# Diagonal correction moved from TensorE to GpSimd and VectorE, and the four-engine pipeline rotated so the transposes and their splits run one trip early

A Trainium2 kernel in raw Bass, reviewed for correctness before it was run.

## The reference

~~~python
import numpy as np
import jax
import jax.numpy as jnp
def _softmax(x, axis=-1):
    return jax.nn.softmax(x, axis=axis)
def _gelu(x):
    return jax.nn.gelu(x, approximate=True)
def _silu(x):
    return jax.nn.silu(x)
def _sigmoid(x):
    return jax.nn.sigmoid(x)
def _layernorm(x, axis=-1, eps=1e-05):
    m = jnp.mean(x, axis=axis, keepdims=True)
    v = jnp.var(x, axis=axis, keepdims=True)
    return (x - m) / jnp.sqrt(v + eps)
def _scatter_add(tgt, idx, src, axis=0):
    return tgt.at[idx].add(src)
def _segment_sum(src, seg, n):
    return jax.ops.segment_sum(src, seg, n)
kernel_name = 'mk_macaron_d1_jaxref_r8_429532'
def setup_inputs(seed: int=0):
    np.random.seed(seed)
    _w = jnp.asarray
    def _L0_attn_setup():
        import jax, jax.numpy as jnp
        import numpy as np
        B, S, D = (8, 256, 128)
        def _forward(x, W_qkv, b_qkv, W_vconv):
            b, s, d = x.shape
            qkv = x @ W_qkv + b_qkv
            q, k, v = jnp.split(qkv, 3, axis=-1)
            scores = jnp.einsum('bid,bjd->bij', q, k) * (1.0 / np.sqrt(d))
            mask = jnp.tril(jnp.ones((s, s), bool))
            scores = jnp.where(mask, scores, -jnp.inf)
            A = jax.nn.softmax(scores, axis=-1)
            w0, w1, w2 = (W_vconv[:, 0], W_vconv[:, 1], W_vconv[:, 2])
            v_prev = jnp.pad(v, ((0, 0), (1, 0), (0, 0)))[:, :s]
            v_next = jnp.pad(v, ((0, 0), (0, 1), (0, 0)))[:, 1:]
            C = w0 * v_prev + w1 * v + w2 * v_next
            out = jnp.einsum('bij,bjc->bic', A, C)
            diagA = jnp.diagonal(A, axis1=1, axis2=2)
            out = out - diagA[:, :, None] * (w2 * v_next)
            return out
        key = jax.random.key(seed)
        k0, k1, k2, k3 = jax.random.split(key, 4)
        x = jax.random.normal(k0, (B, S, D), jnp.float32)
        W_qkv = jax.random.normal(k1, (D, 3 * D), jnp.float32) * (1.0 / np.sqrt(D))
        b_qkv = jax.random.normal(k2, (3 * D,), jnp.float32) * 0.02
        W_vconv = jax.random.normal(k3, (D, 3), jnp.float32) * 0.02
        return {'x': x, 'W_qkv': W_qkv, 'b_qkv': b_qkv, 'W_vconv': W_vconv}
    _L0_attn_in = _L0_attn_setup()
    def _L0_ffn_setup():
        import jax, jax.numpy as jnp
        import numpy as np
        import math
        D_IN = 128
        FEATURES = (512, 512, 128)
        BATCH, SEQ = (8, 256)
        def _conn_dense(kernel_bool, x):
            w = jnp.where(kernel_bool, jnp.float32(1.0), jnp.float32(-1.0))
            return x @ w
        key = jax.random.key(seed)
        kx, kk0, kk1, kk2 = jax.random.split(key, 4)
        x = jax.random.normal(kx, (BATCH, SEQ, D_IN), dtype=jnp.float32)
        k0 = jax.random.randint(kk0, (2 * D_IN, FEATURES[0]), 0, 2).astype(jnp.bool_)
        k1 = jax.random.randint(kk1, (FEATURES[0], FEATURES[1]), 0, 2).astype(jnp.bool_)
        k2 = jax.random.randint(kk2, (FEATURES[1], FEATURES[2]), 0, 2).astype(jnp.bool_)
        s0 = jnp.asarray(1.0 / math.sqrt(2 * D_IN), dtype=jnp.float32)
        s1 = jnp.asarray(1.0 / math.sqrt(FEATURES[0]), dtype=jnp.float32)
        s2 = jnp.asarray(1.0 / math.sqrt(FEATURES[1]), dtype=jnp.float32)
        return {'x': x, 'k0': k0, 'k1': k1, 'k2': k2, 's0': s0, 's1': s1, 's2': s2}
    _L0_ffn_in = _L0_ffn_setup()
    _d = {'L0_attn_x': _L0_attn_in['x'], 'L0_attn_W_qkv': _L0_attn_in['W_qkv'], 'L0_attn_b_qkv': _L0_attn_in['b_qkv'], 'L0_attn_W_vconv': _L0_attn_in['W_vconv'], 'L0_ffn_k0': _L0_ffn_in['k0'], 'L0_ffn_k1': _L0_ffn_in['k1'], 'L0_ffn_k2': _L0_ffn_in['k2'], 'L0_ffn_s0': _L0_ffn_in['s0'], 'L0_ffn_s1': _L0_ffn_in['s1'], 'L0_ffn_s2': _L0_ffn_in['s2']}
    _x0 = _d['L0_attn_x']
    _d['L0_attn_x'] = jax.random.normal(jax.random.fold_in(jax.random.key(seed), 1), (8, 256, 128), dtype=_x0.dtype)
    del _x0
    return _d
def reference(L0_attn_x, L0_attn_W_qkv, L0_attn_b_qkv, L0_attn_W_vconv, L0_ffn_k0, L0_ffn_k1, L0_ffn_k2, L0_ffn_s0, L0_ffn_s1, L0_ffn_s2):
    def _L0_attn_ref(x, W_qkv, b_qkv, W_vconv):
        import jax, jax.numpy as jnp
        import numpy as np
        B, S, D = (8, 256, 128)
        def _forward(x, W_qkv, b_qkv, W_vconv):
            b, s, d = x.shape
            qkv = x @ W_qkv + b_qkv
            q, k, v = jnp.split(qkv, 3, axis=-1)
            scores = jnp.einsum('bid,bjd->bij', q, k) * (1.0 / np.sqrt(d))
            mask = jnp.tril(jnp.ones((s, s), bool))
            scores = jnp.where(mask, scores, -jnp.inf)
            A = jax.nn.softmax(scores, axis=-1)
            w0, w1, w2 = (W_vconv[:, 0], W_vconv[:, 1], W_vconv[:, 2])
            v_prev = jnp.pad(v, ((0, 0), (1, 0), (0, 0)))[:, :s]
            v_next = jnp.pad(v, ((0, 0), (0, 1), (0, 0)))[:, 1:]
            C = w0 * v_prev + w1 * v + w2 * v_next
            out = jnp.einsum('bij,bjc->bic', A, C)
            diagA = jnp.diagonal(A, axis1=1, axis2=2)
            out = out - diagA[:, :, None] * (w2 * v_next)
            return out
        return _forward(x, W_qkv, b_qkv, W_vconv)
    def _L0_ffn_ref(x, k0, k1, k2, s0, s1, s2):
        import jax, jax.numpy as jnp
        import numpy as np
        import math
        D_IN = 128
        FEATURES = (512, 512, 128)
        BATCH, SEQ = (8, 256)
        def _conn_dense(kernel_bool, x):
            w = jnp.where(kernel_bool, jnp.float32(1.0), jnp.float32(-1.0))
            return x @ w
        h = jnp.concatenate([x, -x], axis=-1)
        h = s0 * _conn_dense(k0, h)
        h = jax.nn.relu(h) * 2
        h = s1 * _conn_dense(k1, h)
        h = jax.nn.relu(h) * 2
        h = s2 * _conn_dense(k2, h)
        return h
    x = L0_attn_x
    x = x + 0.5 * _L0_ffn_ref(_layernorm(x, axis=-1), L0_ffn_k0, L0_ffn_k1, L0_ffn_k2, L0_ffn_s0, L0_ffn_s1, L0_ffn_s2)
    x = x + _L0_attn_ref(_layernorm(x, axis=-1), L0_attn_W_qkv, L0_attn_b_qkv, L0_attn_W_vconv)
    x = x + 0.5 * _L0_ffn_ref(_layernorm(x, axis=-1), L0_ffn_k0, L0_ffn_k1, L0_ffn_k2, L0_ffn_s0, L0_ffn_s1, L0_ffn_s2)
    return x
_drawn_inputs = setup_inputs
def setup_inputs(seed=0):
    import zlib
    import numpy as np
    out = dict(_drawn_inputs(seed))
    spreads = {}
    factors = {'L0_attn_W_qkv': 5.759, 'L0_attn_b_qkv': 8.0, 'L0_attn_W_vconv': 5.351}
    for name, (base, spread) in spreads.items():
        noise = np.random.default_rng([zlib.crc32(name.encode()), seed]).standard_normal(out[name].shape)
        drawn = base * np.exp(spread * noise) if base else spread * noise
        out[name] = jnp.asarray(drawn.astype(out[name].dtype))
    for name, factor in factors.items():
        out[name] = (out[name] * factor).astype(out[name].dtype)
    return out
~~~

## The kernel before

This version passed the check below.

~~~python
from contextlib import ExitStack
import concourse.bass as bass
from concourse import mybir
ALU = mybir.AluOpType
ACT = mybir.ActivationFunctionType
AX_X = mybir.AxisListType.X
F32 = mybir.dt.float32
F16 = mybir.dt.float16
BF16 = mybir.dt.bfloat16
U8 = mybir.dt.uint8
P = 128
LN_EPS = 1e-5
MASKED = -1e30
FFN1, FFN2, ATTN = 0, 1, 2
XN_SCALE = 2.0 ** 6
W1_SCALE = 2.0 ** -7
def macaron_kernel(nc, x, w_qkv, b_qkv, w_vconv, k0, k1, k2, s0, s1, s2, out):
    B, S, D = x.shape
    F = k1.shape[0]
    T = S // P
    FB = F // P
    HALF = FB // 2
    assert D == P and T == 2 and FB == 4 and k0.shape[0] == 2 * D and B > 4
    ATTN_SCALE = float(D) ** -0.5
    FINAL_SCALE = 0.5 * 2.0 * 2.0 * 2.0 / (XN_SCALE * W1_SCALE)
    with ExitStack() as ctx:
        def sb(name, shape, dt):
            return ctx.enter_context(nc.sbuf_tensor(name, shape, dt))
        def bank(name, count=1):
            return ctx.enter_context(nc.psum_tensor(name, [P, count, 512], F32))
        def sem(name):
            return ctx.enter_context(nc.semaphore(name))
        x_sb = sb("x_sb", [P, B, T, D], F32)
        k0_u8 = sb("k0_u8", [P, 2, F], U8)
        k1_u8 = sb("k1_u8", [P, FB, F], U8)
        k2_u8 = sb("k2_u8", [P, FB, D], U8)
        w0_diff = sb("w0_diff", [P, F], F16)
        w0 = sb("w0", [P, F], F16)
        w1 = sb("w1", [P, FB, F], F16)
        w2 = sb("w2", [P, FB, D], F16)
        wqkv = sb("wqkv", [P, 3, D], F32)
        bqkv = sb("bqkv", [P, 3], F32)
        wconv = sb("wconv", [P, 3], F32)
        neg_w2conv = sb("neg_w2conv", [P, 1], F32)
        s_cols = sb("s_cols", [P, 3], F32)
        s_pos = sb("s_pos", [P, 2], F32)
        s_neg = sb("s_neg", [P, 2], F32)
        s_sign = sb("s_sign", [P, 2], F32)
        s_abs = sb("s_abs", [P, 2], F32)
        w1_mul = sb("w1_mul", [P, 1], F32)
        w1_add = sb("w1_add", [P, 1], F32)
        ffn_fac_a = sb("ffn_fac_a", [P, 1], F32)
        ffn_fac = sb("ffn_fac", [P, 1], F32)
        zeros = sb("zeros", [P, P], F32)
        ident = sb("ident", [P, P], F32)
        ident_bf = sb("ident_bf", [P, P], BF16)
        mask_bf = sb("mask_bf", [P, P], BF16)
        neg_half = sb("neg_half", [P, T], F32)
        eps = sb("eps", [P, T], F32)
        ln_stats = [sb(f"ln_stats{k}", [P, T, 6], F32) for k in range(3)]
        ln_mv = [sb(f"ln_mv{k}", [P, T, 2], F32) for k in range(3)]
        ln_var = [sb(f"ln_var{k}", [P, T], F32) for k in range(3)]
        ln_rstd = [sb(f"ln_rstd{k}", [P, T], F32) for k in range(3)]
        xn = [sb(f"xn{k}", [P, T, D], F32) for k in range(3)]
        xt_hi = [sb(f"xt_hi{k}", [P, S], F16) for k in range(2)]
        xt_lo = [sb(f"xt_lo{k}", [P, S], F16) for k in range(2)]
        h1_hi = [sb(f"h1_hi{k}", [P, FB, S], F16) for k in range(2)]
        h1_lo = [sb(f"h1_lo{k}", [P, FB, S], F16) for k in range(2)]
        h2_hi = [sb(f"h2_hi{k}", [P, FB, S], F16) for k in range(2)]
        h2_lo = [sb(f"h2_lo{k}", [P, FB, S], F16) for k in range(2)]
        xt_attn = sb("xt_attn", [P, S], F32)
        q_t = sb("q_t", [P, S], F32)
        k_t = sb("k_t", [P, S], F32)
        v_t = sb("v_t", [P, S + 2], F32)
        next_t = sb("next_t", [P, S], F32)
        mid_t = sb("mid_t", [P, S], F32)
        prev_t = sb("prev_t", [P, S], F32)
        pm_t = sb("pm_t", [P, S], F32)
        conv_t = sb("conv_t", [P, S], F32)
        conv_next = sb("conv_next", [P, 2 * T, D], F32)
        neg_max = sb("neg_max", [P, T], F32)
        prob = sb("prob", [P, 3, P], F32)
        prob_sum = sb("prob_sum", [P, T], F32)
        prob_inv = sb("prob_inv", [P, T], F32)
        prob_t = sb("prob_t", [P, 3, P], F32)
        prob_diag = sb("prob_diag", [P, T, P], F32)
        ps_l1 = bank("ps_l1", 2)
        ps_l2 = bank("ps_l2", 2)
        ps_xt = bank("ps_xt")
        ps_l3 = bank("ps_l3")
        ps_a = bank("ps_a")
        ps_b = bank("ps_b")
        s_loaded = sem("s_loaded")
        k0_loaded, k1_loaded, k2_loaded = sem("k0_loaded"), sem("k1_loaded"), sem("k2_loaded")
        wqkv_loaded, attn_small_loaded = sem("wqkv_loaded"), sem("attn_small_loaded")
        X_PARTS = [(0, 1), (1, 2), (2, 4), (4, B)]
        x_loaded = [sem(f"x_loaded{i}") for i in range(len(X_PARTS))]
        stored = sem("stored")
        consts_step = sem("consts_step")
        consts_ready = sem("consts_ready")
        scal_step = sem("scal_step")
        scal_ready = sem("scal_ready")
        fac_ready = sem("fac_ready")
        w0_step, w0_ready, w1_ready, w2_ready = sem("w0_step"), sem("w0_ready"), sem("w1_ready"), sem("w2_ready")
        stats_done = [sem(f"stats_done{k}") for k in range(3)]
        mv_done = [sem(f"mv_done{k}") for k in range(3)]
        var_done = [sem(f"var_done{k}") for k in range(3)]
        rstd_done = [sem(f"rstd_done{k}") for k in range(3)]
        xn_ready = [sem(f"xn_ready{k}") for k in range(3)]
        xt_done = [sem(f"xt_done{k}") for k in range(3)]
        xt_hi_ready = [sem(f"xt_hi_ready{k}") for k in range(2)]
        xt_lo_ready = [sem(f"xt_lo_ready{k}") for k in range(2)]
        l1_done = [sem(f"l1_done{k}") for k in range(2)]
        h1_hi_ready = [sem(f"h1_hi_ready{k}") for k in range(2)]
        h1_lo_ready = [sem(f"h1_lo_ready{k}") for k in range(2)]
        l2_done = [sem(f"l2_done{k}") for k in range(2)]
        h2_hi_ready = [sem(f"h2_hi_ready{k}") for k in range(2)]
        h2_lo_ready = [sem(f"h2_lo_ready{k}") for k in range(2)]
        l3_done = [sem(f"l3_done{k}") for k in range(2)]
        res_done = [sem(f"res_done{k}") for k in range(3)]
        xt_attn_ready = sem("xt_attn_ready")
        q_done, kv_done = sem("q_done"), sem("kv_done")
        q_ready, k_ready, v_ready = sem("q_ready"), sem("k_ready"), sem("v_ready")
        taps_done = sem("taps_done")
        pm_done = sem("pm_done")
        conv_ready = sem("conv_ready")
        scores_done = sem("scores_done")
        max_ready = sem("max_ready")
        probs_ready = sem("probs_ready")
        diag_ready = sem("diag_ready")
        inv_ready = sem("inv_ready")
        conv_next_done, conv_next_ready = sem("conv_next_done"), sem("conv_next_ready")
        prob_t_done, prob_t_ready = sem("prob_t_done"), sem("prob_t_ready")
        attn_out_done = sem("attn_out_done")
        ATTN_LAG, FFN2_LAG, L3_LAG = 1, 2, 3
        ITERS = B + L3_LAG
        LOOP_FROM, LOOP_TO = L3_LAG, B - 1
        def iterations(engine, body):
            for t in range(LOOP_FROM):
                body(t, lambda b: 0 <= b < B)
            with engine.Fori(LOOP_FROM, LOOP_TO) as t:
                body(t, lambda b: True)
            for t in range(LOOP_TO, ITERS):
                body(t, lambda b: 0 <= b < B)
        block = ctx.enter_context(nc.Block())
        @block.sync
        def _(sp):
            def load_x(part):
                a, z = X_PARTS[part]
                sp.dma_start(x_sb[:, a:z], x[a:z].rearrange("b (t p) d -> p b t d", p=P)).then_inc(x_loaded[part], 16)
            load_x(0)
            sp.dma_start(k0_u8[:], k0.rearrange("(c p) f -> p c f", p=P)).then_inc(k0_loaded, 16)
            sp.dma_start(wqkv[:], w_qkv.rearrange("p (c d) -> p c d", c=3)).then_inc(wqkv_loaded, 16)
            for part in range(1, len(X_PARTS)):
                load_x(part)
            with sp.Fori(0, B) as b:
                sp.wait_ge(res_done[FFN2], b + 1)
                sp.dma_start(out[b].rearrange("(t p) d -> p t d", p=P), x_sb[:, b]).then_inc(stored, 16)
            sp.wait_ge(stored, 16 * B)
        @block.gpsimd
        def _(pool):
            pool.dma_start(bqkv[:], b_qkv).then_inc(attn_small_loaded, 16)
            pool.dma_start(wconv[:], w_vconv).then_inc(attn_small_loaded, 16)
            nc.gpsimd.memset(zeros[:], 0.0).then_inc(consts_step, 1)
            nc.gpsimd.memset(neg_half[:], -0.5).then_inc(consts_step, 1)
            nc.gpsimd.memset(v_t[:, 0:1], 0.0).then_inc(consts_step, 1)
            nc.gpsimd.memset(v_t[:, S + 1:S + 2], 0.0).then_inc(consts_step, 1)
            nc.gpsimd.memset(eps[:], LN_EPS).then_inc(consts_step, 1)
            pool.wait_ge(consts_step, 5)
            nc.gpsimd.affine_select(out=ident[:], in_=zeros[:], compare_op=ALU.not_equal, fill=1.0, base=0,
                                    pattern=[[-1, P]], channel_multiplier=1).then_inc(consts_ready, 1)
            nc.gpsimd.affine_select(out=ident_bf[:], in_=zeros[:], compare_op=ALU.not_equal, fill=1.0, base=0,
                                    pattern=[[-1, P]], channel_multiplier=1).then_inc(consts_ready, 1)
            nc.gpsimd.affine_select(out=mask_bf[:], in_=zeros[:], compare_op=ALU.is_ge, fill=MASKED, base=0,
                                    pattern=[[-1, P]], channel_multiplier=1).then_inc(consts_ready, 1)
            def rstd(k, b):
                pool.wait_ge(mv_done[k], T * (b + 1))
                nc.gpsimd.tensor_tensor(ln_var[k][:], ln_mv[k][:, :, 1], eps[:], ALU.add).then_inc(var_done[k], 1)
                pool.wait_ge(var_done[k], b + 1)
                nc.gpsimd.tensor_tensor(ln_rstd[k][:], ln_var[k][:], neg_half[:], ALU.pow).then_inc(rstd_done[k], 1)
            def conv_values(b):
                pool.wait_ge(v_ready, b + 1)
                for tap, (dst, w) in enumerate(((prev_t, wconv[:, 0:1]), (mid_t, wconv[:, 1:2]), (next_t, neg_w2conv[:]))):
                    nc.gpsimd.tensor_tensor(dst[:], v_t[:, tap:tap + S], w.to_broadcast([P, S]), ALU.mult).then_inc(taps_done, 1)
                pool.wait_ge(taps_done, 3 * (b + 1))
                nc.gpsimd.tensor_tensor(pm_t[:], prev_t[:], mid_t[:], ALU.add).then_inc(pm_done, 1)
                pool.wait_ge(pm_done, b + 1)
                nc.gpsimd.tensor_tensor(conv_t[:], pm_t[:], next_t[:], ALU.subtract).then_inc(conv_ready, 1)
            def diagonal(b):
                pool.wait_ge(probs_ready, T * (b + 1))
                for i in range(T):
                    last = nc.gpsimd.tensor_tensor(prob_diag[:, i], prob[:, 2 * i], ident[:], ALU.mult)
                last.then_inc(diag_ready, 1)
            def body(t, live):
                if live(t - ATTN_LAG):
                    conv_values(t - ATTN_LAG)
                if live(t + 1):
                    rstd(FFN1, t + 1)
                if live(t - ATTN_LAG):
                    diagonal(t - ATTN_LAG)
                if live(t):
                    rstd(ATTN, t)
                if live(t - ATTN_LAG):
                    rstd(FFN2, t - ATTN_LAG)
            pool.wait_ge(attn_small_loaded, 32)
            nc.gpsimd.tensor_scalar(neg_w2conv[:], wconv[:, 2:3], -1.0, 1.0, ALU.mult, ALU.mult).then_inc(consts_step, 1)
            pool.wait_ge(consts_step, 6)
            rstd(FFN1, 0)
            iterations(pool, body)
        @block.scalar
        def _(act):
            for i, s in enumerate((s0, s1, s2)):
                act.dma_start(s_cols[:, i:i + 1], s.partition_broadcast(P)).then_inc(s_loaded, 16)
            act.dma_start(k1_u8[:], k1.rearrange("(c p) f -> p c f", p=P)).then_inc(k1_loaded, 16)
            act.dma_start(k2_u8[:], k2.rearrange("(c p) f -> p c f", p=P)).then_inc(k2_loaded, 16)
            def split_hi_xt(k, b):
                act.wait_ge(xt_done[k], b + 1)
                nc.scalar.activation(xt_hi[k][:], ps_xt[:, 0, 0:S], ACT.Copy, scale=XN_SCALE).then_inc(xt_hi_ready[k], 1)
            def split_hi(k, b, half, done, ps, hi, ready):
                act.wait_ge(done[k], 2 * b + half + 1)
                nc.scalar.activation(hi[k][:, HALF * half:HALF * half + HALF], ps[:, half], ACT.Relu).then_inc(ready[k], 1)
            def h1_hi_half(k, b, half):
                split_hi(k, b, half, l1_done, ps_l1, h1_hi, h1_hi_ready)
            def h2_hi_half(k, b, half):
                split_hi(k, b, half, l2_done, ps_l2, h2_hi, h2_hi_ready)
            def copy_xt_attn(b):
                act.wait_ge(xt_done[ATTN], b + 1)
                nc.scalar.copy(xt_attn[:], ps_a[:, 0, 0:S]).then_inc(xt_attn_ready, 1)
            def kv_bias(b):
                act.wait_ge(kv_done, b + 1)
                nc.scalar.activation(k_t[:], ps_b[:, 0, 0:S], ACT.Identity, bias=bqkv[:, 1:2]).then_inc(k_ready, 1)
                if not isinstance(b, int) or b > 0:
                    act.wait_ge(conv_ready, b)
                nc.scalar.activation(v_t[:, 1:S + 1], ps_b[:, 0, S:2 * S], ACT.Identity, bias=bqkv[:, 2:3]).then_inc(v_ready, 1)
            def softmax_exp(b):
                act.wait_ge(max_ready, T * (b + 1))
                nc.scalar.activation(prob[:, 0], ps_b[:, 0, 0:P], ACT.Exp, bias=neg_max[:, 0:1],
                                     accum_out=prob_sum[:, 0:1]).then_inc(probs_ready, 1)
                nc.scalar.activation(prob[:, 1:3], ps_b[:, 0, P:3 * P], ACT.Exp, bias=neg_max[:, 1:2],
                                     accum_out=prob_sum[:, 1:2]).then_inc(probs_ready, 1)
            def copy_conv_next(b):
                act.wait_ge(conv_next_done, b + 1)
                nc.scalar.copy(conv_next[:], ps_a[:, 0]).then_inc(conv_next_ready, 1)
            def copy_prob_t(b):
                act.wait_ge(prob_t_done, b + 1)
                nc.scalar.copy(prob_t[:], ps_b[:, 0, 0:3 * P]).then_inc(prob_t_ready, 1)
            def body(t, live):
                a, f = t - ATTN_LAG, t - FFN2_LAG
                if live(t):
                    split_hi_xt(FFN1, t)
                if live(a):
                    copy_xt_attn(a)
                if live(t):
                    h1_hi_half(FFN1, t, 0)
                    h1_hi_half(FFN1, t, 1)
                if live(a):
                    kv_bias(a)
                if live(t):
                    h2_hi_half(FFN1, t, 0)
                if live(f):
                    split_hi_xt(FFN2, f)
                if live(a):
                    softmax_exp(a)
                if live(t):
                    h2_hi_half(FFN1, t, 1)
                if live(f):
                    h1_hi_half(FFN2, f, 0)
                    h1_hi_half(FFN2, f, 1)
                if live(a):
                    copy_conv_next(a)
                    copy_prob_t(a)
                if live(f):
                    h2_hi_half(FFN2, f, 0)
                    h2_hi_half(FFN2, f, 1)
            act.wait_ge(scal_ready, 1)
            act.wait_ge(k1_loaded, 16)
            nc.scalar.activation(w1[:], k1_u8[:], ACT.Identity, bias=w1_add[:], scale=w1_mul[:]).then_inc(w1_ready, 1)
            act.wait_ge(attn_small_loaded, 32)
            act.wait_ge(consts_step, 5)
            iterations(act, body)
        @block.vector
        def _(dve):
            def source_ready(k, b):
                if k == FFN1:
                    part = next(i for i, (a, z) in enumerate(X_PARTS) if b < z) if isinstance(b, int) else len(X_PARTS) - 1
                    dve.wait_ge(x_loaded[part], 16)
                else:
                    wait_apart(res_done[FFN1 if k == ATTN else ATTN], (b + 1) * (1 if k == ATTN else T))
            def wait_apart(semaphore, value):
                if not isinstance(value, int):
                    register = dve.to_reg(value)
                dve.wait_ge(s_loaded, 48)
                dve.wait_ge(semaphore, value)
            def ln_moments(k, b):
                source_ready(k, b)
                for i in range(T):
                    nc.vector.bn_stats(ln_stats[k][:, i], x_sb[:, b, i]).then_inc(stats_done[k], 1)
                wait_apart(stats_done[k], T * (b + 1))
                for i in range(T):
                    nc.vector.bn_aggr(ln_mv[k][:, i], ln_stats[k][:, i]).then_inc(mv_done[k], 1)
            def ln_apply(k, b):
                dve.wait_ge(rstd_done[k], b + 1)
                if not isinstance(b, int) or b > 0:
                    dve.wait_ge(xt_done[k], b)
                for i in range(T):
                    last = nc.vector.tensor_scalar(xn[k][:, i], x_sb[:, b, i], ln_mv[k][:, i, 0:1],
                                                   ln_rstd[k][:, i:i + 1], ALU.subtract, ALU.mult)
                last.then_inc(xn_ready[k], 1)
            def split_lo_xt(k, b):
                dve.wait_ge(xt_hi_ready[k], b + 1)
                nc.vector.scalar_tensor_tensor(out=xt_lo[k][:], in0=ps_xt[:, 0, 0:S], scalar=XN_SCALE, in1=xt_hi[k][:],
                                               op0=ALU.mult, op1=ALU.subtract).then_inc(xt_lo_ready[k], 1)
            def split_lo(k, b, half, ps, hi, lo, hi_ready, lo_ready):
                dve.wait_ge(hi_ready[k], 2 * b + half + 1)
                blocks = slice(HALF * half, HALF * half + HALF)
                nc.vector.scalar_tensor_tensor(out=lo[k][:, blocks], in0=ps[:, half], scalar=0.0, in1=hi[k][:, blocks],
                                               op0=ALU.max, op1=ALU.subtract).then_inc(lo_ready[k], 1)
            def h1_lo_half(k, b, half):
                split_lo(k, b, half, ps_l1, h1_hi, h1_lo, h1_hi_ready, h1_lo_ready)
            def h2_lo_half(k, b, half):
                split_lo(k, b, half, ps_l2, h2_hi, h2_lo, h2_hi_ready, h2_lo_ready)
            def ffn_residual(k, b):
                dve.wait_ge(l3_done[k], b + 1)
                nc.vector.scalar_tensor_tensor(out=x_sb[:, b], in0=ps_l3[:, 0, 0:T * D], scalar=ffn_fac[:], in1=x_sb[:, b],
                                               op0=ALU.mult, op1=ALU.add).then_inc(res_done[k], 1)
            def q_bias_scale(b):
                dve.wait_ge(q_done, b + 1)
                nc.vector.tensor_scalar(q_t[:], ps_a[:, 0, 0:S], bqkv[:, 0:1], ATTN_SCALE, ALU.add, ALU.mult).then_inc(q_ready, 1)
            def softmax_max(b):
                dve.wait_ge(scores_done, b + 1)
                for i, (a, z) in enumerate(((0, P), (P, 3 * P))):
                    nc.vector.tensor_reduce(neg_max[:, i:i + 1], ps_b[:, 0, a:z], AX_X, ALU.max, negate=True).then_inc(max_ready, 1)
            def softmax_inverse(b):
                dve.wait_ge(probs_ready, T * (b + 1))
                nc.vector.reciprocal(prob_inv[:], prob_sum[:]).then_inc(inv_ready, 1)
            def attn_residual(b):
                dve.wait_ge(inv_ready, b + 1)
                dve.wait_ge(attn_out_done, b + 1)
                for i in range(T):
                    nc.vector.scalar_tensor_tensor(out=x_sb[:, b, i], in0=ps_a[:, 0, i * D:(i + 1) * D], scalar=prob_inv[:, i:i + 1],
                                                   in1=x_sb[:, b, i], op0=ALU.mult, op1=ALU.add).then_inc(res_done[ATTN], 1)
            def body(t, live):
                a, f, g = t - ATTN_LAG, t - FFN2_LAG, t - L3_LAG
                if live(t):
                    split_lo_xt(FFN1, t)
                    h1_lo_half(FFN1, t, 0)
                    h1_lo_half(FFN1, t, 1)
                if live(f):
                    ln_apply(FFN2, f)
                if live(a):
                    q_bias_scale(a)
                if live(g):
                    ffn_residual(FFN2, g)
                if live(t):
                    h2_lo_half(FFN1, t, 0)
                if live(f):
                    split_lo_xt(FFN2, f)
                if live(a):
                    softmax_max(a)
                if live(t):
                    h2_lo_half(FFN1, t, 1)
                if live(f):
                    h1_lo_half(FFN2, f, 0)
                    h1_lo_half(FFN2, f, 1)
                if live(t + 1):
                    ln_moments(FFN1, t + 1)
                if live(a):
                    softmax_inverse(a)
                if live(t + 1):
                    ln_apply(FFN1, t + 1)
                if live(t):
                    ffn_residual(FFN1, t)
                    ln_moments(ATTN, t)
                if live(a):
                    attn_residual(a)
                    ln_moments(FFN2, a)
                if live(t):
                    ln_apply(ATTN, t)
                if live(f):
                    h2_lo_half(FFN2, f, 0)
                    h2_lo_half(FFN2, f, 1)
            dve.wait_ge(s_loaded, 48)
            nc.vector.tensor_scalar(s_pos[:], s_cols[:, 0:2], 0.0, None, ALU.is_gt).then_inc(scal_step, 1)
            nc.vector.tensor_scalar(s_neg[:], s_cols[:, 0:2], 0.0, None, ALU.is_lt).then_inc(scal_step, 1)
            dve.wait_ge(scal_step, 2)
            nc.vector.tensor_tensor(s_sign[:], s_pos[:], s_neg[:], ALU.subtract).then_inc(scal_step, 1)
            dve.wait_ge(scal_step, 3)
            nc.vector.tensor_scalar(w1_mul[:], s_sign[:, 1:2], 2.0 * W1_SCALE, None, ALU.mult)
            nc.vector.tensor_scalar(w1_add[:], s_sign[:, 1:2], -W1_SCALE, None, ALU.mult).then_inc(scal_ready, 1)
            ln_moments(FFN1, 0)
            dve.wait_ge(k0_loaded, 16)
            nc.vector.tensor_tensor(w0_diff[:], k0_u8[:, 0], k0_u8[:, 1], ALU.subtract).then_inc(w0_step, 1)
            dve.wait_ge(w0_step, 1)
            nc.vector.tensor_scalar(w0[:], w0_diff[:], s_sign[:, 0:1], None, ALU.mult).then_inc(w0_ready, 1)
            ln_apply(FFN1, 0)
            nc.vector.tensor_tensor(s_abs[:], s_cols[:, 0:2], s_sign[:], ALU.mult).then_inc(scal_step, 1)
            dve.wait_ge(scal_step, 4)
            nc.vector.tensor_tensor(ffn_fac_a[:], s_abs[:, 0:1], s_abs[:, 1:2], ALU.mult).then_inc(scal_step, 1)
            dve.wait_ge(scal_step, 5)
            nc.vector.scalar_tensor_tensor(out=ffn_fac[:], in0=ffn_fac_a[:], scalar=FINAL_SCALE, in1=s_cols[:, 2:3],
                                           op0=ALU.mult, op1=ALU.mult).then_inc(fac_ready, 1)
            dve.wait_ge(k2_loaded, 16)
            nc.vector.tensor_scalar(w2[:], k2_u8[:], 2.0, -1.0, ALU.mult, ALU.add).then_inc(w2_ready, 1)
            dve.wait_ge(attn_small_loaded, 32)
            dve.wait_ge(fac_ready, 1)
            iterations(dve, body)
        @block.tensor
        def _(pe):
            def transpose_rows(k, b):
                pe.wait_ge(xn_ready[k], b + 1)
                ps = ps_a if k == ATTN else ps_xt
                if k == ATTN and (not isinstance(b, int) or b > 0):
                    pe.wait_ge(res_done[ATTN], T * b)
                for i in range(T):
                    last = nc.tensor.transpose(ps[:, 0, i * P:(i + 1) * P], xn[k][:, i], ident[:])
                last.then_inc(xt_done[k], 1)
            def layer1(k, b):
                pe.wait_ge(xt_lo_ready[k], b + 1)
                for half in range(2):
                    for c in range(HALF):
                        block_out = HALF * half + c
                        w = w0[:, block_out * P:(block_out + 1) * P]
                        dst = ps_l1[:, half, c * S:(c + 1) * S]
                        nc.tensor.matmul(dst, w, xt_hi[k][:], start=True, stop=False)
                        last = nc.tensor.matmul(dst, w, xt_lo[k][:], start=False, stop=True)
                    last.then_inc(l1_done[k], 1)
            def layer2_half(k, b, half):
                for c in range(HALF):
                    block_out = HALF * half + c
                    dst = ps_l2[:, half, c * S:(c + 1) * S]
                    for j in range(FB):
                        if half == 0 and c == 0 and j % HALF == 0:
                            pe.wait_ge(h1_lo_ready[k], 2 * b + j // HALF + 1)
                        w = w1[:, j, block_out * P:(block_out + 1) * P]
                        nc.tensor.matmul(dst, w, h1_hi[k][:, j], start=(j == 0), stop=False)
                        last = nc.tensor.matmul(dst, w, h1_lo[k][:, j], start=False, stop=(j == FB - 1))
                last.then_inc(l2_done[k], 1)
            def layer3(k, b):
                if k == FFN1 and (not isinstance(b, int) or b >= L3_LAG):
                    pe.wait_ge(res_done[FFN2], b - L3_LAG + 1)
                if k == FFN1 and isinstance(b, int) and 0 < b < L3_LAG:
                    pe.wait_ge(res_done[FFN1], b)
                if k == FFN2:
                    if isinstance(b, int):
                        pe.wait_ge(res_done[FFN1], min(b + L3_LAG, B))
                        if b + L3_LAG > B:
                            pe.wait_ge(res_done[FFN2], b)
                    else:
                        pe.wait_ge(res_done[FFN1], b + L3_LAG)
                pe.wait_ge(h2_lo_ready[k], 2 * (b + 1))
                for i in range(T):
                    for j in range(FB):
                        rows = slice(i * P, (i + 1) * P)
                        dst = ps_l3[:, 0, i * D:(i + 1) * D]
                        nc.tensor.matmul(dst, h2_hi[k][:, j, rows], w2[:, j], start=(j == 0), stop=False)
                        last = nc.tensor.matmul(dst, h2_lo[k][:, j, rows], w2[:, j], start=False, stop=(j == FB - 1))
                last.then_inc(l3_done[k], 1)
            def project_qkv(b):
                pe.wait_ge(xt_attn_ready, b + 1)
                nc.tensor.matmul(ps_b[:, 0, 0:S], wqkv[:, 1], xt_attn[:], start=True, stop=True)
                nc.tensor.matmul(ps_b[:, 0, S:2 * S], wqkv[:, 2], xt_attn[:], start=True, stop=True).then_inc(kv_done, 1)
                nc.tensor.matmul(ps_a[:, 0, 0:S], wqkv[:, 0], xt_attn[:], start=True, stop=True).then_inc(q_done, 1)
            def scores(b):
                pe.wait_ge(q_ready, b + 1)
                pe.wait_ge(k_ready, b + 1)
                pe.wait_ge(v_ready, b + 1)
                nc.tensor.matmul(ps_b[:, 0, 0:P], q_t[:, 0:P], k_t[:, 0:P], start=True, stop=False)
                nc.tensor.matmul(ps_b[:, 0, 0:P], ident_bf[:], mask_bf[:], start=False, stop=True)
                nc.tensor.matmul(ps_b[:, 0, P:3 * P], q_t[:, P:S], k_t[:], start=True, stop=False, skip_group_check=True)
                nc.tensor.matmul(ps_b[:, 0, 2 * P:3 * P], ident_bf[:], mask_bf[:], start=False, stop=True,
                                 skip_group_check=True).then_inc(scores_done, 1)
            def transpose_conv(b):
                pe.wait_ge(conv_ready, b + 1)
                for n, src in enumerate((conv_t, next_t)):
                    for i in range(T):
                        last = nc.tensor.transpose(ps_a[:, 0, (T * n + i) * P:(T * n + i + 1) * P], src[:, i * P:(i + 1) * P], ident[:])
                last.then_inc(conv_next_done, 1)
            def transpose_probs(b):
                pe.wait_ge(probs_ready, T * (b + 1))
                for n in range(3):
                    last = nc.tensor.transpose(ps_b[:, 0, n * P:(n + 1) * P], prob[:, n], ident[:])
                last.then_inc(prob_t_done, 1)
            def attend(b):
                pe.wait_ge(conv_next_ready, b + 1)
                pe.wait_ge(prob_t_ready, b + 1)
                pe.wait_ge(diag_ready, b + 1)
                for i in range(T):
                    dst = ps_a[:, 0, i * D:(i + 1) * D]
                    for j in range(i + 1):
                        nc.tensor.matmul(dst, prob_t[:, i + j], conv_next[:, j], start=(j == 0), stop=False)
                    last = nc.tensor.matmul(dst, prob_diag[:, i], conv_next[:, T + i], start=False, stop=True)
                last.then_inc(attn_out_done, 1)
            def body(t, live):
                a, f, g = t - ATTN_LAG, t - FFN2_LAG, t - L3_LAG
                if live(t):
                    transpose_rows(FFN1, t)
                if live(a):
                    transpose_rows(ATTN, a)
                if live(t):
                    layer1(FFN1, t)
                if live(a):
                    project_qkv(a)
                if live(g):
                    layer3(FFN2, g)
                if live(t):
                    layer2_half(FFN1, t, 0)
                if live(f):
                    transpose_rows(FFN2, f)
                if live(a):
                    scores(a)
                if live(t):
                    layer2_half(FFN1, t, 1)
                if live(f):
                    layer1(FFN2, f)
                if live(a):
                    transpose_conv(a)
                    transpose_probs(a)
                if live(t):
                    layer3(FFN1, t)
                if live(a):
                    attend(a)
                if live(f):
                    layer2_half(FFN2, f, 0)
                    layer2_half(FFN2, f, 1)
            pe.wait_ge(consts_ready, 3)
            pe.wait_ge(w0_ready, 1)
            pe.wait_ge(w1_ready, 1)
            pe.wait_ge(w2_ready, 1)
            pe.wait_ge(wqkv_loaded, 16)
            iterations(pe, body)
_INS = ['L0_attn_x', 'L0_attn_W_qkv', 'L0_attn_b_qkv', 'L0_attn_W_vconv', 'L0_ffn_k0', 'L0_ffn_k1', 'L0_ffn_k2',
        'L0_ffn_s0', 'L0_ffn_s1', 'L0_ffn_s2']
def kernel(**inputs):
    import numpy as np
    import concourse.bacc as bacc
    from concourse.bass_utils import run_bass_kernel_spmd
    nc = bacc.Bacc("TRN2", target_bir_lowering=False, num_devices=1)
    arrays, args = {}, []
    for name in _INS:
        a = np.ascontiguousarray(inputs[name])
        if a.ndim == 0 or name[-2:] in ("s0", "s1", "s2"):
            a = a.reshape(1, 1)
        if name.endswith("b_qkv"):
            a = np.ascontiguousarray(a.reshape(3, -1).T)
        arrays[f"in_{name}"] = a
        args.append(nc.dram_tensor(f"in_{name}", a.shape, mybir.dt.from_np(a.dtype), kind="ExternalInput").ap())
    x_shape = inputs['L0_attn_x'].shape
    out = nc.dram_tensor("out_y", x_shape, F32, kind="ExternalOutput").ap()
    macaron_kernel(nc, *args, out)
    r = run_bass_kernel_spmd(nc, [arrays], core_ids=[0])
    return r.results[0]["out_y"]
~~~

## The change

The diagonal term of the attention output no longer goes through a diagonal matrix on TensorE. VectorE extracts the diagonal of the probabilities with a fused multiply-reduce and normalises it. GpSimd then scales the shifted-value rows by it and adds them to the residual stream before the attention residual lands.

The loop bodies are also rotated. The FFN1 transpose and hi/lo split, the attention transpose, the FFN2 normalisation and the second half of FFN2 layer 2's split are moved across the trip boundary, so that TensorE finds its operands ready at the start of each trip.

~~~diff
--- before.py
+++ after.py
@@ -82,9 +82,12 @@
         prob = sb("prob", [P, 3, P], F32)
         prob_sum = sb("prob_sum", [P, T], F32)
         prob_inv = sb("prob_inv", [P, T], F32)
         prob_t = sb("prob_t", [P, 3, P], F32)
-        prob_diag = sb("prob_diag", [P, T, P], F32)
+        diag_block = sb("diag_block", [P, T, P], F32)
+        prob_diag = sb("prob_diag", [P, T], F32)
+        diag_weight = sb("diag_weight", [P, T], F32)
+        diag_term = sb("diag_term", [P, T, D], F32)
         ps_l1 = bank("ps_l1", 2)
         ps_l2 = bank("ps_l2", 2)
         ps_xt = bank("ps_xt")
         ps_l3 = bank("ps_l3")
@@ -126,10 +129,13 @@
         conv_ready = sem("conv_ready")
         scores_done = sem("scores_done")
         max_ready = sem("max_ready")
         probs_ready = sem("probs_ready")
-        diag_ready = sem("diag_ready")
+        diag_done = sem("diag_done")
         inv_ready = sem("inv_ready")
+        diag_weight_ready = sem("diag_weight_ready")
+        diag_term_done = sem("diag_term_done")
+        diag_added = sem("diag_added")
         conv_next_done, conv_next_ready = sem("conv_next_done"), sem("conv_next_ready")
         prob_t_done, prob_t_ready = sem("prob_t_done"), sem("prob_t_ready")
         attn_out_done = sem("attn_out_done")
         ATTN_LAG, FFN2_LAG, L3_LAG = 1, 2, 3
@@ -185,20 +191,22 @@
                 pool.wait_ge(taps_done, 3 * (b + 1))
                 nc.gpsimd.tensor_tensor(pm_t[:], prev_t[:], mid_t[:], ALU.add).then_inc(pm_done, 1)
                 pool.wait_ge(pm_done, b + 1)
                 nc.gpsimd.tensor_tensor(conv_t[:], pm_t[:], next_t[:], ALU.subtract).then_inc(conv_ready, 1)
-            def diagonal(b):
-                pool.wait_ge(probs_ready, T * (b + 1))
-                for i in range(T):
-                    last = nc.gpsimd.tensor_tensor(prob_diag[:, i], prob[:, 2 * i], ident[:], ALU.mult)
-                last.then_inc(diag_ready, 1)
+            def add_diagonal(b):
+                pool.wait_ge(conv_next_ready, b + 1)
+                pool.wait_ge(diag_weight_ready, b + 1)
+                nc.gpsimd.tensor_tensor(diag_term[:], conv_next[:, T:2 * T], diag_weight[:].unsqueeze(2).to_broadcast([P, T, D]),
+                                        ALU.mult).then_inc(diag_term_done, 1)
+                pool.wait_ge(diag_term_done, b + 1)
+                nc.gpsimd.tensor_tensor(x_sb[:, b], x_sb[:, b], diag_term[:], ALU.add).then_inc(diag_added, 1)
             def body(t, live):
                 if live(t - ATTN_LAG):
                     conv_values(t - ATTN_LAG)
                 if live(t + 1):
                     rstd(FFN1, t + 1)
                 if live(t - ATTN_LAG):
-                    diagonal(t - ATTN_LAG)
+                    add_diagonal(t - ATTN_LAG)
                 if live(t):
                     rstd(ATTN, t)
                 if live(t - ATTN_LAG):
                     rstd(FFN2, t - ATTN_LAG)
@@ -244,11 +252,11 @@
             def copy_prob_t(b):
                 act.wait_ge(prob_t_done, b + 1)
                 nc.scalar.copy(prob_t[:], ps_b[:, 0, 0:3 * P]).then_inc(prob_t_ready, 1)
             def body(t, live):
-                a, f = t - ATTN_LAG, t - FFN2_LAG
-                if live(t):
-                    split_hi_xt(FFN1, t)
+                a, f, g = t - ATTN_LAG, t - FFN2_LAG, t - L3_LAG
+                if live(g):
+                    h2_hi_half(FFN2, g, 1)
                 if live(a):
                     copy_xt_attn(a)
                 if live(t):
                     h1_hi_half(FFN1, t, 0)
@@ -270,14 +278,16 @@
                     copy_conv_next(a)
                     copy_prob_t(a)
                 if live(f):
                     h2_hi_half(FFN2, f, 0)
-                    h2_hi_half(FFN2, f, 1)
+                if live(t + 1):
+                    split_hi_xt(FFN1, t + 1)
             act.wait_ge(scal_ready, 1)
             act.wait_ge(k1_loaded, 16)
             nc.scalar.activation(w1[:], k1_u8[:], ACT.Identity, bias=w1_add[:], scale=w1_mul[:]).then_inc(w1_ready, 1)
             act.wait_ge(attn_small_loaded, 32)
             act.wait_ge(consts_step, 5)
+            split_hi_xt(FFN1, 0)
             iterations(act, body)
         @block.vector
         def _(dve):
             def source_ready(k, b):
@@ -329,46 +339,51 @@
             def softmax_max(b):
                 dve.wait_ge(scores_done, b + 1)
                 for i, (a, z) in enumerate(((0, P), (P, 3 * P))):
                     nc.vector.tensor_reduce(neg_max[:, i:i + 1], ps_b[:, 0, a:z], AX_X, ALU.max, negate=True).then_inc(max_ready, 1)
-            def softmax_inverse(b):
+            def softmax_weights(b):
                 dve.wait_ge(probs_ready, T * (b + 1))
                 nc.vector.reciprocal(prob_inv[:], prob_sum[:]).then_inc(inv_ready, 1)
+                for i in range(T):
+                    nc.vector.tensor_tensor_reduce(diag_block[:, i], prob[:, 2 * i], ident[:], 1.0, 0.0, ALU.mult, ALU.add,
+                                                   prob_diag[:, i:i + 1]).then_inc(diag_done, 1)
+                dve.wait_ge(inv_ready, b + 1)
+                dve.wait_ge(diag_done, T * (b + 1))
+                nc.vector.tensor_tensor(diag_weight[:], prob_diag[:], prob_inv[:], ALU.mult).then_inc(diag_weight_ready, 1)
             def attn_residual(b):
-                dve.wait_ge(inv_ready, b + 1)
+                dve.wait_ge(diag_added, b + 1)
                 dve.wait_ge(attn_out_done, b + 1)
                 for i in range(T):
                     nc.vector.scalar_tensor_tensor(out=x_sb[:, b, i], in0=ps_a[:, 0, i * D:(i + 1) * D], scalar=prob_inv[:, i:i + 1],
                                                    in1=x_sb[:, b, i], op0=ALU.mult, op1=ALU.add).then_inc(res_done[ATTN], 1)
             def body(t, live):
                 a, f, g = t - ATTN_LAG, t - FFN2_LAG, t - L3_LAG
-                if live(t):
-                    split_lo_xt(FFN1, t)
+                if live(g):
+                    h2_lo_half(FFN2, g, 1)
+                if live(t):
                     h1_lo_half(FFN1, t, 0)
                     h1_lo_half(FFN1, t, 1)
-                if live(f):
-                    ln_apply(FFN2, f)
                 if live(a):
                     q_bias_scale(a)
                 if live(g):
                     ffn_residual(FFN2, g)
+                if live(t + 1):
+                    ln_moments(FFN1, t + 1)
                 if live(t):
                     h2_lo_half(FFN1, t, 0)
                 if live(f):
                     split_lo_xt(FFN2, f)
                 if live(a):
                     softmax_max(a)
+                if live(t + 1):
+                    ln_apply(FFN1, t + 1)
+                if live(a):
+                    softmax_weights(a)
                 if live(t):
                     h2_lo_half(FFN1, t, 1)
                 if live(f):
                     h1_lo_half(FFN2, f, 0)
                     h1_lo_half(FFN2, f, 1)
-                if live(t + 1):
-                    ln_moments(FFN1, t + 1)
-                if live(a):
-                    softmax_inverse(a)
-                if live(t + 1):
-                    ln_apply(FFN1, t + 1)
                 if live(t):
                     ffn_residual(FFN1, t)
                     ln_moments(ATTN, t)
                 if live(a):
@@ -377,9 +392,12 @@
                 if live(t):
                     ln_apply(ATTN, t)
                 if live(f):
                     h2_lo_half(FFN2, f, 0)
-                    h2_lo_half(FFN2, f, 1)
+                if live(t + 1):
+                    split_lo_xt(FFN1, t + 1)
+                if live(a):
+                    ln_apply(FFN2, a)
             dve.wait_ge(s_loaded, 48)
             nc.vector.tensor_scalar(s_pos[:], s_cols[:, 0:2], 0.0, None, ALU.is_gt).then_inc(scal_step, 1)
             nc.vector.tensor_scalar(s_neg[:], s_cols[:, 0:2], 0.0, None, ALU.is_lt).then_inc(scal_step, 1)
             dve.wait_ge(scal_step, 2)
@@ -402,8 +420,9 @@
             dve.wait_ge(k2_loaded, 16)
             nc.vector.tensor_scalar(w2[:], k2_u8[:], 2.0, -1.0, ALU.mult, ALU.add).then_inc(w2_ready, 1)
             dve.wait_ge(attn_small_loaded, 32)
             dve.wait_ge(fac_ready, 1)
+            split_lo_xt(FFN1, 0)
             iterations(dve, body)
         @block.tensor
         def _(pe):
             def transpose_rows(k, b):
@@ -482,22 +501,16 @@
                 last.then_inc(prob_t_done, 1)
             def attend(b):
                 pe.wait_ge(conv_next_ready, b + 1)
                 pe.wait_ge(prob_t_ready, b + 1)
-                pe.wait_ge(diag_ready, b + 1)
                 for i in range(T):
                     dst = ps_a[:, 0, i * D:(i + 1) * D]
                     for j in range(i + 1):
-                        nc.tensor.matmul(dst, prob_t[:, i + j], conv_next[:, j], start=(j == 0), stop=False)
-                    last = nc.tensor.matmul(dst, prob_diag[:, i], conv_next[:, T + i], start=False, stop=True)
+                        last = nc.tensor.matmul(dst, prob_t[:, i + j], conv_next[:, j], start=(j == 0), stop=(j == i))
                 last.then_inc(attn_out_done, 1)
             def body(t, live):
                 a, f, g = t - ATTN_LAG, t - FFN2_LAG, t - L3_LAG
                 if live(t):
-                    transpose_rows(FFN1, t)
-                if live(a):
-                    transpose_rows(ATTN, a)
-                if live(t):
                     layer1(FFN1, t)
                 if live(a):
                     project_qkv(a)
                 if live(g):
@@ -520,10 +533,16 @@
                 if live(a):
                     attend(a)
                 if live(f):
                     layer2_half(FFN2, f, 0)
+                if live(t + 1):
+                    transpose_rows(FFN1, t + 1)
+                if live(f):
                     layer2_half(FFN2, f, 1)
+                if live(t):
+                    transpose_rows(ATTN, t)
             pe.wait_ge(consts_ready, 3)
+            transpose_rows(FFN1, 0)
             pe.wait_ge(w0_ready, 1)
             pe.wait_ge(w1_ready, 1)
             pe.wait_ge(w2_ready, 1)
             pe.wait_ge(wqkv_loaded, 16)
~~~

## The check

The check is the build for the chip, then a run in the instruction-level simulator with its race detector on. The run must end, and the outputs must be finite and agree with the reference within bounds. The ways it can end:

A. it passes
B. a data race: two accesses to the same memory (SBUF, PSUM or DRAM) that nothing orders, a PSUM bank conflict among them
C. a semaphore race: a wait that different increments can meet, or an increment or clear that is not ordered with a wait and can change what the wait sees
D. deadlock or hang: instructions wait on each other for ever, whether the build finds the cycle, the simulator stops, or the run times out
E. NaN or inf turns up in an output or on the way
F. wrong values: finite, but they differ from the reference by more than the check allows
G. a read of memory that was never written or still holds another tile's data, or an access out of bounds
H. the build refuses the kernel: no space, an operand or instruction that the hardware rules do not allow, or a check of the builder such as low-precision accumulation
I. the chip stops the program with an error

## The review, before the run

Notation: in trip t, a=t-1, f=t-2, g=t-3; B=8, trips 0..10, with 3..6 in `Fori`.

**New cross-engine access to `x_sb[:, b]` (least trust).** GpSimd now updates it in place.
- Earlier DVE readers are `bn_stats` and `ln_apply(ATTN, a)` in trip t-1. `xn_ready[ATTN]` → transpose → projection → scores → `softmax_max` → exp → `diag_weight_ready` orders them before the add.
- The later user, `attn_residual`, has `dve.wait_ge(diag_added, b + 1)`.
- Other batches occupy other addresses, and the store waits for `res_done[FFN2]`.

**Other new buffers.**
- `diag_block`, `prob_diag`: written by DVE, which waits `diag_done` at T*(b+1); there are two increments per batch.
- `prob_inv`: DVE waits `inv_ready` before reading it. It is rewritten only after `ln_moments(FFN2, a)` waited on `res_done[ATTN]`.
- `diag_weight`: rewritten after `attn_residual` saw `diag_added`, which follows GpSimd's read.
- `diag_term`: the read follows `diag_term_done`. The next write needs the next `diag_weight_ready`, which follows `diag_added`.
- `conv_next`: GpSimd is a new reader. It waits `diag_term_done` before the next `conv_values` raises `conv_ready`; TensorE then transposes and ACT overwrites. Ordered.
- `prob`: DVE is a new reader. It finishes under `diag_done` before the next `max_ready` lets ACT overwrite.
- `ident`: DVE has no direct wait on `consts_ready`, but TensorE's wait for 3 precedes every probability.

**PSUM after the rotation.**
- `ps_xt`: `transpose_rows(FFN1, t+1)` follows `layer1(FFN2, f)`, or `layer1(FFN1, t)` when f is dead. Either waited for `xt_lo_ready`, so both readers are done.
- `ps_a`: `transpose_rows(ATTN, t)` follows `attend(a)` and waits `res_done[ATTN]` ≥ 2t, which is exactly both increments of `attn_residual(t-1)`.
- `ps_l2`: half 1 of FFN2 is now read in the next trip. `layer3(FFN2, g)` waits `h2_lo_ready` 2(g+1) before `layer2_half(FFN1, t, 0)` writes.
- `ps_l1`, `ps_l3`, `ps_b`: their guards are unchanged and still hold.
- `attend`: row 0 is one start+stop matmul and row 1 is start then stop. Groups are sequential in the bank.

**SBUF reuse across the rotation.** `xt_hi`/`xt_lo` for t+1 wait on a transpose issued after `layer1` of t. `h2_hi[1]` half 1 waits on `l2_done` issued after the previous `layer3`. `ln_mv[0]` and `ln_rstd[0]` are rewritten after `split_lo_xt(FFN1, t)`, which implies the old `ln_apply` completed. The same argument holds for FFN2 through `split_lo_xt(FFN2, f)`.

**Deadlock.** One steady trip sorts without a cycle.
- DVE `softmax_weights` needs only exp.
- `layer3(FFN1, t)` needs DVE past `ln_apply(FFN1, t+1)`. That needs GpSimd past `conv_values(a)`, hence only `kv_bias(a)`.
- `add_diagonal` needs `copy_conv_next`, which needs `layer1(FFN2, f)` and `transpose_conv`, both earlier on TensorE.
- The last TensorE step needs `ln_apply(ATTN, t)`, which needs `rstd(ATTN, t)` after `add_diagonal`.
- The DVE tail needs transposes TensorE issues before that step.

**Prologue and tail.** TensorE transposes batch 0 before its weight waits, and ACT and DVE each split batch 0 once before `iterations`. At t=7 no t+1 work is emitted by any engine. FFN2 batch 7 does half 0 at t=9 and half 1 at t=10, then `layer3`. The counts close.

**Values.** `prob[:, 2 * i]` picks blocks 0 and 2, the diagonal blocks. `conv_next[:, T:2 * T]` holds -w2·v_next by row. Multiplying by diag·inv and adding equals the old matmul term times `prob_inv`. Masked entries are 0, so products with `ident` stay finite. The broadcast `[P, T, 1]` to `[P, T, D]` fits.

**Remaining doubt.** `tensor_tensor_reduce` with positional scale, scalar, ops and accumulator is new here, as is a register-indexed GpSimd operand. Either could be refused by the builder. Semaphores number well under the 256 on the core, of which some are reserved, and the new tiles add about 1 KiB per partition net.

Chances: A 83%, B 5%, C 1%, D 2%, E 1%, F 2%, G 1%, H 4%, I 1%.
Forecast: A.

## The result

The version passed the check.

## Which parts matter

Each of these was run through the same check:

- the change without its part at lines 490 to 526 (from `nc.tensor.matmul(dst, prob_t[:, i + j], conv_next[:, j], start=(j == 0`) of the kernel before: was refused by the build ("AssertionError: matmul output partition dimension mismatch: expected 1 (lhsT free dimension), but got 128 /   line 548, in _: iterations(pe, body) /   line 146, in iterations: body(t, lambda b: 0 <= b < B)")

## Why

The full version passed. The orderings below come from reading the code; none was removed in a run, and every counterfactual is marked "not run".

**GpSimd's in-place add to `x_sb[:, b]`.** This is the new shared access.
- GpSimd starts only after `pool.wait_ge(diag_weight_ready, b + 1)`. That increment lies downstream of exp, scores, the projection and the attention transpose. The transpose waited for `xn_ready[ATTN]`, so the last earlier VectorE reader of that batch, `ln_apply(ATTN, b)`, has finished.
- VectorE's later read and write wait at `dve.wait_ge(diag_added, b + 1)`.
- Without that wait, both engines would update the same batch unordered (not run).

**The wait between VectorE and GpSimd.** VectorE's order is `ln_apply(FFN1, t + 1)`, then `softmax_weights(a)`.
- `ln_apply` waits for `rstd_done`. `softmax_weights` raises `diag_weight_ready`.
- GpSimd's order is `conv_values`, `rstd(FFN1, t + 1)`, then `add_diagonal`.
- So GpSimd supplies the rstd before it waits for the diagonal weight.
- If `add_diagonal` stood before `rstd(FFN1, t + 1)`, GpSimd would wait for a weight that VectorE raises only after the `ln_apply` it is stuck in. That would be a deadlock (not run).

**`ps_a` and the early attention transpose.** `transpose_rows(ATTN, t)` waits for `res_done[ATTN]` to reach `T * b`, that is 2t. `attn_residual(t-1)` brings the count to 2t, and it needs `attn_out_done` from `attend(a)`. TensorE issues `attend(a)` earlier in the same trip. Had the transpose stood before `attend(a)`, TensorE would wait on its own later work (not run).

**`ps_xt`.** `transpose_rows(FFN1, t + 1)` has no wait written for the old readers of the bank. An earlier wait on TensorE covers them. `layer1(FFN2, f)`, earlier on TensorE, waited at `pe.wait_ge(xt_lo_ready[k], b + 1)`, so both splits of the old contents are done. Where f is not live, `layer1(FFN1, t)` gives the same guarantee. Moved above `layer1(FFN2, f)`, the transpose would lose this guard; what would remain is its own wait on `xn_ready[FFN1]`, which `ln_apply(FFN1, t + 1)` raises after `split_lo_xt(FFN2, f)` in VectorE's order (not run).

**`ps_l2`, half 1, held across a trip.** FFN2's half 1 is written late in one trip and read by `h2_hi_half(FFN2, g, 1)` and `h2_lo_half(FFN2, g, 1)` at the top of the next. `layer3(FFN2, g)` waits at `pe.wait_ge(h2_lo_ready[k], 2 * (b + 1))` before TensorE reaches either FFN1 half. The counts stay in order, 2b+1 and then 2b+2, because only the trip changed.

**Prologue and tail.** Batch 0's transpose and its two splits are issued once before `iterations`. Later batches use `live(t + 1)`, which stops at t=6. The `Fori` runs t=3..6, so t+1 is at most 7.

**Values.** The old group added diag(prob)·conv_next and then multiplied by `prob_inv`. The new code multiplies the diagonal by `prob_inv` first and adds the product to `x_sb`. This is the same sum in another order. `stop=(j == i)` now closes each group on its last remaining matmul.

**The run with a part left out.** Without the part at lines 490 to 526 the build refused the kernel: "matmul output partition dimension mismatch: expected 1 (lhsT free dimension), but got 128". `prob_diag` is now `[P, T]`, so the old `prob_diag[:, i]` used as lhsT has a free size of 1. The removal of that matmul must therefore travel with the reshaped tile. The build stopped there, so the run says nothing about the rotation of the TensorE body. No run shown isolates the GpSimd add, the VectorE reordering or the ScalarE reordering.

## On a chip

The pass leaves the speed open: by the Trainium skill's SBUF page, a VectorE instruction with two SBUF inputs contends with a GpSimd instruction that reads SBUF, and the second to issue blocks. The diagonal work now has three such VectorE instructions where it had none, and its two GpSimd instructions each cover twice as many elements as before; no timing is shown. Nothing shown is a run on a chip.

## The review in hindsight

The forecast was right. The deciding steps were the `x_sb[:, b]` chain, closed on one side through `diag_weight_ready` and on the other by `dve.wait_ge(diag_added, b + 1)`, and the sort of one steady trip.

That sort included the critical point that `ln_apply(FFN1, t+1)` needs GpSimd past `conv_values(a)`, and through it `kv_bias(a)`. It would have been stronger had it said why: `rstd(FFN1, t + 1)` stands before `add_diagonal(a)`, and the reverse order would close a cycle through `diag_weight_ready`.

The doubts about `tensor_tensor_reduce` and the register-indexed GpSimd operand were fair to raise, since neither appears in the earlier kernel. The passing build settles both. The review did not say that the reshaped `prob_diag` and the shortened `attend` depend on each other, which the run with that part left out shows.

## What to carry to other kernels

When a tile keeps its name but changes shape, find every old use of it. Here the old matmul operand on the new `prob_diag` was refused by the build. When an operation moves across a trip boundary, look again for what guards the buffer it overwrites, because the guard may be an earlier wait on the same engine rather than a line beside the write. When a new wait links two engines, list both engines' code order and check that each supplies the other before it blocks.
